# A change to a kernel

A Trainium2 kernel in Tile. Each change is traced through the code before it is run; then its result is given, and at the end why.

## The inputs

From the reference program:

~~~python
kernel_name = 'mk_conv_seq_d2_conv_nchw512_ba0c9a'
def setup_inputs(seed: int = 0):
    np.random.seed(seed)
    _w = jnp.asarray
    def _rec_inputs():
        import jax
        import jax.numpy as jnp
        _gk = jax.random.key(seed)
        x = -0.0003929 + 0.9999 * jax.random.normal(jax.random.fold_in(_gk, 1), (8, 512, 64, 64), jnp.float32)
        return x
    x = _rec_inputs()
    def _L0_conv_setup():
        import jax, jax.numpy as jnp
        import numpy as np
        B, C, H, W = (8, 512, 64, 64)
        K = 8
        def conv1x1(x, w, b):
            return jnp.einsum('bchw,oc->bohw', x, w) + b[None, :, None, None]
        def maxpool2x2(x):
            b, c, h, w = x.shape
            return x.reshape(b, c, h // 2, 2, w // 2, 2).max(axis=(3, 5))
        key = jax.random.key(seed)
        ks = jax.random.split(key, 9)
        Cqk, Cv = (C // K, C // 2)
        sc = lambda fan_in: 1.0 / np.sqrt(fan_in)
        return {'x': jax.random.normal(ks[0], (B, C, H, W), jnp.float32), 'Wf': jax.random.normal(ks[1], (Cqk, C), jnp.float32) * sc(C), 'bf': jnp.zeros((Cqk,), jnp.float32), 'Wg': jax.random.normal(ks[2], (Cqk, C), jnp.float32) * sc(C), 'bg': jnp.zeros((Cqk,), jnp.float32), 'Wh': jax.random.normal(ks[3], (Cv, C), jnp.float32) * sc(C), 'bh': jnp.zeros((Cv,), jnp.float32), 'Wv': jax.random.normal(ks[4], (C, Cv), jnp.float32) * sc(Cv), 'bv': jnp.zeros((C,), jnp.float32), 'gamma': jnp.float32(0.5)}
    _L0_conv_all = _L0_conv_setup()
    _L0_conv_in = {k: v for k, v in _L0_conv_all.items() if k in ('Wf', 'bf', 'Wg', 'bg', 'Wh', 'bh', 'Wv', 'bv', 'gamma', )}
    del _L0_conv_all
    def _L1_conv_setup():
        import jax, jax.numpy as jnp
        import numpy as np
        PARAM = 10.0
        EPS = 1e-10
        def delu(x):
            return PARAM * jax.nn.relu(x) + jnp.exp(PARAM * jnp.minimum(x, 0.0))
        key = jax.random.key(seed)
        ks = jax.random.split(key, 8)
        B, C, H, W = (8, 512, 64, 64)
        d = C // 8
        x = jax.random.normal(ks[0], (B, C, H, W), dtype=jnp.float32)
        wq = jax.random.normal(ks[1], (d, C), dtype=jnp.float32) * 0.02
        bq = jnp.zeros((d,), dtype=jnp.float32)
        wk = jax.random.normal(ks[2], (d, C), dtype=jnp.float32) * 0.02
        bk = jnp.zeros((d,), dtype=jnp.float32)
        wv = jax.random.normal(ks[3], (C, C), dtype=jnp.float32) * 0.02
        bv = jnp.zeros((C,), dtype=jnp.float32)
        gamma = jnp.zeros((1,), dtype=jnp.float32) + 0.5
        return {'x': x, 'wq': wq, 'bq': bq, 'wk': wk, 'bk': bk, 'wv': wv, 'bv': bv, 'gamma': gamma}
    _L1_conv_all = _L1_conv_setup()
    _L1_conv_in = {k: v for k, v in _L1_conv_all.items() if k in ('wq', 'bq', 'wk', 'bk', 'wv', 'bv', 'gamma', )}
    del _L1_conv_all
    return {
        "x": x,
        "L0_conv_Wf": _L0_conv_in["Wf"],
        "L0_conv_bf": _L0_conv_in["bf"],
        "L0_conv_Wg": _L0_conv_in["Wg"],
        "L0_conv_bg": _L0_conv_in["bg"],
        "L0_conv_Wh": _L0_conv_in["Wh"],
        "L0_conv_bh": _L0_conv_in["bh"],
        "L0_conv_Wv": _L0_conv_in["Wv"],
        "L0_conv_bv": _L0_conv_in["bv"],
        "L0_conv_gamma": _L0_conv_in["gamma"],
        "L1_conv_wq": _L1_conv_in["wq"],
        "L1_conv_bq": _L1_conv_in["bq"],
        "L1_conv_wk": _L1_conv_in["wk"],
        "L1_conv_bk": _L1_conv_in["bk"],
        "L1_conv_wv": _L1_conv_in["wv"],
        "L1_conv_bv": _L1_conv_in["bv"],
        "L1_conv_gamma": _L1_conv_in["gamma"],
    }
~~~

## The kernel

This version passes the check below. Parts that the changes do not touch are left out, as marked.

~~~python
from contextlib import ExitStack
import concourse.bass as bass
import concourse.tile as tile
from concourse import mybir
from concourse._compat import with_exitstack
from concourse.masks import make_identity
F32 = mybir.dt.float32
U16 = mybir.dt.uint16
AF = mybir.ActivationFunctionType
ALU = mybir.AluOpType
AX = mybir.AxisListType
PARAM = 10.0
EPS = 1e-10
P = 128
QP = 32
CH = 512
# ... lines 17 to 39 left out
):
    nc = tc.nc
    B, C, H, W = x.shape
    N = H * W
    D = WfT.shape[1]
    CV = WhT.shape[1]
    KT = C // P
    VT = CV // P
    NCHUNK = N // CH
    M = N // 4
    MT = M // P
    NT = CH // P
    TOTAL = B * NCHUNK
    HN = CH // 2
    xr = x.rearrange("b (k p) h w -> b p k (h w)", p=P)
# ... lines 55 to 70 stand in the diff
    w_kqk = const.tile([P, KT, 3 * D], F32, name="w_kqk")
    b_kq = const.tile([P, 2], F32, name="b_kq")
    b_v1 = const.tile([P, C], F32, name="b_v1")
    g1 = const.tile([P, 1], F32, name="g1")
    ident = const.tile([P, P], F32, name="ident")
    make_identity(nc, ident)
    two = const.tile([P, D], F32, name="two")
    nc.gpsimd.tensor_tensor(two, ident[:, 0:D], ident[:, D : 2 * D], ALU.add)
    ones = const.tile([P, P], F32, name="ones")
    nc.gpsimd.memset(ones, 1.0)
    kk = const.tile([P, CH], F32, name="kk")
    kb = const.tile([P, P], F32, name="kb")
    nc.gpsimd.memset(kb, 0.0)
    gb_v0 = const.tile([P, KT], F32, name="gb_v0")
    b10_kq = const.tile([P, 2], F32, name="b10_kq")
    def winograd_weights(name, a11, a12, a21, a22, shape):
        t = const.tile([P, 4] + shape, F32, name=name)
        s1, s2, s3, s4 = (t[:, i] for i in range(4))
        def form():
            nc.vector.tensor_tensor(s1, a21, a22, ALU.add)
            nc.vector.tensor_tensor(s2, s1, a11, ALU.subtract)
# ... lines 92 to 103 stand in the diff
    def load_late():
        nc.sync.dma_start(out=w_v, in_=WvT.rearrange("(k p) o -> p k o", p=P))
        nc.sync.dma_start(out=b_v0, in_=bv0.rearrange("(k p) -> p k", p=P))
        nc.sync.dma_start(out=g0, in_=gamma0.to_broadcast([P, 1]))
        nc.sync.dma_start(out=w_kqk[:, :, 0:D], in_=wkT.rearrange("(k p) o -> p k o", p=P))
        nc.sync.dma_start(out=w_kqk[:, :, D : 2 * D], in_=wqT.rearrange("(k p) o -> p k o", p=P))
        nc.sync.dma_start(out=w_kqk[:, :, 2 * D : 3 * D], in_=wkT.rearrange("(k p) o -> p k o", p=P))
        for e in range(2):
            nc.sync.dma_start(out=b_kq[e * D : (e + 1) * D, e : e + 1], in_=bk.rearrange("(p o) -> p o", o=1))
# ... lines 113 to 123 left out
    chk = const.tile([P, 2, TOTAL], F32, name="chk")
    def half(e):
        return slice(e * D, (e + 1) * D)
    def run(ctx, general):
        xa = ctx.enter_context(tc.tile_pool(name="xa", bufs=1))
# ... lines 129 to 135 stand in the diff
        temp = ctx.enter_context(tc.tile_pool(name="temp", bufs=7))
# ... lines 137 to 147 stand in the diff
        x_a, x_b = {}, {}
        def load_a(a):
            b, j = divmod(a, NCHUNK)
            if a == LEAD - 2:
                x_a[a] = xb.tile([P, KT, CH], F32, tag="xb", name=f"xa_{a}")
            elif a < LEAD - 2 and a % 3 < 2:
                if a == 0:
                    x_a["early"] = work1.tile([P, 2, KT, CH], F32, tag="E", name="x_early")
                x_a[a] = x_a["early"][:, a % 3]
            else:
                x_a[a] = xa.tile([P, KT, CH], F32, tag="xa", name=f"xa_{a}")
            if a == 0:
# ... lines 160 to 166 stand in the diff
            return TOTAL - NCHUNK <= s < TOTAL - 1
        def load_b(s):
            b, j = divmod(s, NCHUNK)
            if waits(s - 1) and s % 2:
                x_b[s] = xa.tile([P, KT, CH], F32, tag="xa", name=f"xb_{s}")
            else:
# ... lines 173 to 180 stand in the diff
            nc.vector.tensor_reduce(
                dst.rearrange("p (a b) -> p a b", b=W // 2),
                src.rearrange("p (a r b c) -> p a b r c", r=2, b=W // 2, c=2),
                AX.XY, ALU.max,
            )
        def image_of(a):
            b, j = divmod(a, NCHUNK)
            if j == 0 and b not in st:
                st[b] = {
                    "g": image.tile([P, MT // 2, P], F32, tag="g", name=f"g_{b}"),
                    "vT": image.tile([P, MT, CV], F32, tag="vT", name=f"vT_{b}"),
                    "ks": image.tile([P, NCHUNK], F32, tag="ks", name=f"ks_{b}"),
# ... lines 193 to 278 stand in the diff
            w = w.rearrange("p (h v n) -> p h v n", h=2, v=VT)
            nc.scalar.copy(w, vps[a].bitcast(U16).rearrange("p v (n h) -> p h v n", h=2))
        def turn_v(a):
            u = work1.tile([P, 2 * NT, P], U16, tag="u0", name=f"uv_{a}")[:, 0 : 2 * VT, :]
            turned_halves["v", a] = u
            nc.sync.dma_start_transpose(out=u, in_=halves["v", a])
        def join_v(a):
            b, j = divmod(a, NCHUNK)
            v = st[b]["vT"][:, j, :].bitcast(U16).rearrange("p (v c h) -> p h v c", v=VT, h=2)
            nc.scalar.copy(v, turned_halves["v", a].rearrange("p (h v) c -> p h v c", h=2))
# ... lines 289 to 294 left out
        def sums_of_v(b):
# ... lines 296 to 299 left out
            s1, s2, s3, s4 = (
                work1.tile([P, hm, P], F32, tag=f"S{i}", name=f"S{i}_{b}") for i in range(1, 5)
            )
            nc.gpsimd.tensor_tensor(s1, a21, a22, ALU.add)
            nc.gpsimd.tensor_tensor(s2, s1, a11, ALU.subtract)
            nc.gpsimd.tensor_tensor(s4, a12, s2, ALU.subtract)
            nc.gpsimd.tensor_tensor(s3, a11, a21, ALU.subtract)
# ... lines 307 to 313 stand in the diff
                es[s] = work1.tile([P, MT, CH], F32, tag="E", name=f"E_{s}")
            for e in range(2):
                nc.scalar.activation(es[s][:, 2 * i + e, :], sc[e], AF.Exp)
        def weigh_general(s, t):
            g = st[s // NCHUNK]["g"]
            sc = [bank(f"s_{s}_{t}_{e}") for e in range(2)]
            for e in range(2):
                nc.tensor.matmul(
                    sc[e], fs[s][half(e), bass.ts(t, P)], g[half(e), :, :], start=True, stop=True
# ... lines 323 to 328 left out
            if t == 0:
                es[s] = work1.tile([P, MT, CH], F32, tag="E", name=f"E_{s}")
# ... lines 331 to 338 left out
        def weigh_two(s, i):
# ... lines 340 to 352 left out
        def total(s):
# ... lines 354 to 358 left out
            for i in range(NT):
                nc.tensor.matmul(
                    pt[bass.ts(i, QP), :], ones[:, 0:QP], sums[s][:, 0, bass.ts(i, P)],
                    start=True, stop=True,
                )
        def invert(s):
            if by_quarters(s):
                rq[s] = work1.tile([P, P], F32, tag="rq", name=f"rq_{s}")
            else:
                rq[s] = rtots[s] = bank(f"rtot_{s}")
            nc.vector.reciprocal(rq[s], totals[s])
# ... lines 370 to 376 stand in the diff
            for i in range(NT):
                row = ident[:, i * QP : i * QP + 1].to_broadcast([P, P])
# ... lines 379 to 387 stand in the diff
            nc.scalar.activation(pt, rq[s], AF.Copy, accum_out=chk[:, 1, s : s + 1])
        def block(s, i, j):
            return es[s][:, bass.ts(i, MT // 2), bass.ts(j, HN)]
        def normalize_block(s, i, j):
            b = block(s, i, j)
            r = rtots[s][:, bass.ts(j, HN)].unsqueeze(1).to_broadcast([P, MT // 2, HN])
            nc.vector.tensor_tensor(b, b, r, ALU.mult)
        def sums_of_e(s, i):
            if i == 1:
                te[s] = {1: block(s, 0, 0), 2: block(s, 1, 0), 3: block(s, 1, 1)}
# ... lines 398 to 405 left out
            else:
                te[s][4] = blocks(f"T4_{s}", "T4")
                nc.vector.tensor_tensor(te[s][4], te[s][6], block(s, 1, 0), ALU.subtract)
        def attend(s, at, ts):
            v7, hm, m = st[s // NCHUNK]["v7"], MT // 2, {}
            def product(i):
                m[i] = bank(f"M{i}_{s}")[:, 0:HN]
                for k in range(hm):
                    nc.tensor.matmul(
                        m[i], v7[i][:, k, :], te[s][i][:, k, :], start=(k == 0), stop=(k == hm - 1)
                    )
# ... lines 417 to 424 stand in the diff
                m["u2"] = m["m1"][:, HN:CH]
# ... lines 426 to 433 stand in the diff
                o, u3 = os_[s], m["u3"][:, 0:HN]
                nc.vector.tensor_tensor(u3, m["u2"], m[7], ALU.add)
                nc.vector.tensor_tensor(o[:, 1, HN:CH], u3, m[5], ALU.add)
            def out_4():
                o, u3 = os_[s], m["u3"][:, 0:HN]
                nc.vector.tensor_tensor(o[:, 1, 0:HN], u3, m[4], ALU.subtract)
                nc.vector.tensor_tensor(to[s][:, 1], o[:, 1, HN:CH], to[s][:, 0], ALU.subtract)
                nc.vector.tensor_tensor(to[s][:, 2], o[:, 1, HN:CH], o[:, 0, HN:CH], ALU.subtract)
                nc.vector.tensor_tensor(to[s][:, 3], to[s][:, 1], o[:, 1, 0:HN], ALU.subtract)
            outs = {2: out_2, 6: out_6, 5: out_5, 7: out_7, 4: out_4}
# ... lines 444 to 447 left out
        def project(s, at, t, t_store):
# ... lines 449 to 451 left out
            def product(i):
                o, u = os_[s], to[s]
                b = {
                    1: o[:, 0, 0:HN], 2: o[:, 1, 0:HN], 3: o[:, 1, HN:CH],
                    4: u[:, 3], 5: u[:, 0], 6: u[:, 1], 7: u[:, 2],
                }[i]
                more = i in (6, 5, 3)
                if not more:
                    m[i] = bank(f"N{i}_{s}").rearrange("p (k n) -> p k n", k=2)
                a = m[1] if more else m[i]
                for k in range(2):
                    nc.tensor.matmul(
                        a[:, k, :], w_v7[i][:, bass.ts(k, P)], b, start=not more and k == 0,
                        stop=True, skip_group_check=more or k > 0,
                    )
# ... lines 467 to 474 left out
            def add(ij, i, op):
                nc.vector.tensor_tensor(of_x(*ij), of_x(*ij), m[i], op)
# ... lines 477 to 527 left out
            u = work1.tile([P, 2 * NT, P], U16, tag="u2", name=f"uk_{s}")
# ... lines 529 to 570 left out
        def gather(s, at, t, t_out):
            b, j = divmod(s, NCHUNK)
            G, m = st[b]["G"], {}
            def product():
                pg = m["pg"] = bank(f"pg_{s}")
                for t in range(NT):
                    nc.tensor.matmul(
                        pg[half(t % 2), :], kTs[s][:, t, :], xTs[s][:, t, :],
                        start=(t < 2), stop=(t >= NT - 2),
                    )
# ... lines 581 to 609 left out
        def turn_G_now(b, at, t):
            s = st[b]
            def product():
                pt = bank(f"pGT_{b}").rearrange("p (k d) -> p k d", d=P)[:, :, 0:D]
                for k in range(KT):
                    nc.tensor.matmul(
                        pt[:, k, :], s["G"][:, bass.ts(k, P)], two, start=True, stop=True
                    )
                gT = s["gT"] = work1.tile([P, KT, D], F32, tag="gT", name=f"gT_{b}")
                nc.scalar.mul(gT, pt, g1)
# ... lines 620 to 644 left out
        def make_KV(b, at, t, t_out):
            s = st[b]
            hc = C // 2
            def product():
                pkv = s["pkv"] = bank(f"pkv_{b}")
                for k in range(KT):
                    for h in range(2):
                        nc.tensor.matmul(
                            pkv[half(h), 0:hc], s["gT"][:, k, :], s["w_v1"][:, k, bass.ts(h, hc)],
                            start=(k == 0), stop=(k == KT - 1),
                        )
            def out():
                kv = s["kv"] = work1.tile([P, C], F32, tag="kv", name=f"kv_{b}")
                for h in range(2):
                    c = bass.ts(h, hc)
                    nc.vector.scalar_tensor_tensor(
                        kv[half(h), c], b_v1[half(h), c], s["ksum"][half(h)], s["pkv"][half(h), 0:hc],
                        ALU.mult, ALU.add,
                    )
                nc.gpsimd.tensor_copy(kv[half(1), 0:hc], kv[half(0), 0:hc])
                nc.vector.tensor_copy(kv[half(0), hc:C], kv[half(1), hc:C])
            at(t, product)
            at(t_out, out)
# ... lines 668 to 674 stand in the diff
                        qq[pair][:, bass.ts(i, P)], start=True, stop=True,
                    )
            def inversion():
                rd = work1.tile([P, P], F32, tag="rq", name=f"rq_pd_{pair}")
                nc.vector.reciprocal(rd, m["pd"])
                d = rows.tile([2 * NT, P], F32, tag="rn", name=f"rn_{pair}_row")
                nc.sync.dma_start(out=d, in_=rd[0 : P : QP // 2, :])
                rn = m["rn"] = scratch(f"rn_{pair}")
                for e in range(2):
                    row = d.rearrange("(i e) n -> e i n", e=2)[e : e + 1]
                    nc.sync.dma_start(
                        out=rn[half(e)].rearrange("p (i n) -> p i n", n=P),
                        in_=row.to_broadcast([D, NT, P]),
                    )
            def out():
                nc.vector.tensor_tensor(qq[pair], qq[pair], m["rn"], ALU.mult)
            at(t, product)
            at(t_invert, inversion)
            at(t_out, out)
        def finish(pair, ks, at, t, t_out):
            b, jp = divmod(pair, NCHUNK // 2)
            m = {}
            def product():
                kv = st[b]["kv"]
# ... lines 699 to 705 stand in the diff
                        )
                        nc.scalar.copy(y[:, i, e, :], pa)
            def out():
                nc.gpsimd.dma_start(
                    out=outr[b, :, ks[0] : ks[0] + 2, bass.ts(jp, 2 * CH)],
                    in_=m["y"].rearrange("p k e n -> p k (e n)"), accum_op=ALU.add,
                )
            at(t, product)
            if t_out is None:
                late["out"] = out
            else:
                at(t_out, out)
        def place(s, *tiles):
            b, j = divmod(s, NCHUNK)
            x_last[s] = []
            for t in tiles:
                k, n = len(x_last[s]), t.shape[1]
                nc.sync.dma_start(out=t, in_=outr[b, :, k : k + n, bass.ts(j, CH)])
# ... lines 724 to 730 stand in the diff
            ))
        def place_half(s, *tags):
            place(s, *(work1.tile([P, 2, CH], F32, tag=t, name=f"x1_{s}_{t}") for t in tags))
        def place_two(s):
            e = work1.tile([P, MT, CH], F32, tag="E", name=f"x1_{s}")
            place(s, e[:, 0:KT, :])
            place(s + 1, e[:, KT:MT, :])
        def divisors(pair):
            if "d" not in late:
                late["d"] = bank("d").rearrange("p (i t e) -> p i t e", t=NT, e=2)[:, 0 : NCHUNK // 2]
# ... lines 741 to 745 left out
        def invert_divisors(n):
            if n == 0:
                late["rd"] = small.tile([P, NCHUNK // 2, NT, 2], F32, tag="rd", name="rd")
# ... lines 749 to 761 left out
        def finish_last(pair, k):
            b, jp = divmod(pair, NCHUNK // 2)
            for e in range(2):
                pa = bank(f"pa_{pair}_{k}_{e}")
# ... lines 766 to 784 left out
        def step(s):
            here, after = 0 <= s < TOTAL, 0 <= s + 1 < TOTAL
            a = s + LEAD
            b, j = divmod(s, NCHUNK)
            b_c = b - 1
# ... lines 790 to 795 stand in the diff
                at(0.5, load_b, s)
            if TOTAL - NCHUNK <= s < TOTAL - 1:
                at(24.9, load_b, s + 1)
            if 0 <= a and a + 2 < LEAD:
                at(0.0, load_a, a + 2)
            if LEAD <= a + 1 < TOTAL:
                at(38.5, load_a, a + 1)
            if c_here and here and j == 0:
# ... lines 804 to 815 stand in the diff
            if 0 <= s - 1 < TOTAL:
                late_k = waits(s - 1)
                if late_k:
# ... lines 819 to 822 left out
                elif here:
# ... lines 824 to 842 left out
            if c_here and here and j == 0:
                at(3.6 if a < TOTAL else 0.2, start_kb, b_c)
                if a < TOTAL:
# ... lines 846 to 848 left out
                if a >= TOTAL:
                    make_KV(b_c, at, 21.4, 24.2)
            if s == TOTAL - NCHUNK:
                at(8.0, late["out"])
            if c_here and here and j == 1 and a <= TOTAL:
                make_KV(b_c, at, 5.5, 5.55)
            if c_here and here and j == 0:
                normalize(pair, at, 17.87 if a < TOTAL else 12.65, 22.6 if a < TOTAL else 13.7, 38.6)
            if c_here and here and j % 2 == 1 and j < NCHUNK - 1:
                normalize(pair + 1, at, 16.15 if a <= TOTAL else 12.65, 22.6 if a <= TOTAL else 13.7, 38.6)
            if c_here and here and j % 2 == 1:
                cover = a == TOTAL
# ... lines 861 to 876 stand in the diff
                    at(18.7, turn_v, a - 1)
                    at(32.0, join_v, a - 1)
# ... lines 879 to 887 stand in the diff
                if here:
                    at(5.7, weigh_two, n, 0)
                    at(7.5, weigh_two, n, 2)
                    for m, t in ((2, 9.3), (4, 10.6), (6, 11.8), (8, 13.1)):
                        at(t, sum_of_e, n, m)
# ... lines 893 to 899 stand in the diff
                    t, t_invert = 19.55, 19.6
                else:
# ... lines 902 to 915 stand in the diff
                at(36.0, sums_of_e, n, 2)
            if here:
                project(s, at, 24.8, 37.6)
                if not waits(s):
                    at(35.0, features, s)
                    if s < TOTAL - 1:
# ... lines 922 to 937 left out
            first = TOTAL - NCHUNK
# ... lines 939 to 948 left out
            if s == TOTAL:
# ... lines 950 to 968 left out
                for i, p in enumerate(pairs):
# ... lines 970 to 974 left out
                    for h in range(2):
                        at(8.5 + 4 * i + 2 * h, store_last, p, h)
# ... lines 977 to 985 stand in the diff
            step(s)
    ENGINES = {
# ... lines 988 to 990 left out
    with ExitStack() as stack, tc.manual_schedule(engines=ENGINES):
        run(stack, general=False)
    least = const.tile([P, 1], F32, name="least")
    good = const.tile([P, 2 * TOTAL], F32, name="good")
    nc.vector.tensor_scalar(good, chk.rearrange("p c s -> p (c s)"), SAFE, None, ALU.is_lt)
    nc.vector.tensor_reduce(least, good, AX.X, ALU.min)
    with tc.tile_pool(name="row", bufs=1, space=bass.MemoryType.PSUM) as last:
# ... lines 998 to 1036 left out
~~~

## The check

Each version is built for the chip and then run in the instruction-level simulator with its race detector on. The run must end, and the outputs must be finite and agree with the reference within bounds. A version can fail by a data race, a semaphore race, a deadlock, NaN or inf, wrong values, a read of memory that it has not written, or a refusal by the build. The simulator fills memory that was never written with NaN and refuses most reads of bytes that still belong to an earlier tile. Tile gives a tile its slot at its first write; tiles of one tag take their slots in the order in which the code first writes them, while other ready work may be reordered; a deadlock over slots is found when the kernel is built.

## Change 1, to the kernel above

~~~diff
--- before.py
+++ after.py
@@ -55,16 +55,9 @@
     outr = out.rearrange("b (k p) h w -> b p k (h w)", p=P)
     wv1r = wvT.rearrange("(k p) o -> p k o", p=P)
     const = ctx.enter_context(tc.tile_pool(name="const", bufs=1))
-    w_fg = const.tile([P, KT, 2 * D], F32, name="w_fg")
-    nc.scalar.dma_start(out=w_fg[:, :, 0:D], in_=WfT.rearrange("(k p) o -> p k o", p=P))
-    nc.scalar.dma_start(out=w_fg[:, :, D : 2 * D], in_=WgT.rearrange("(k p) o -> p k o", p=P))
-    w_h = const.tile([P, KT, CV], F32, name="w_h")
-    nc.scalar.dma_start(out=w_h, in_=WhT.rearrange("(k p) o -> p k o", p=P))
+    w_p = const.tile([P, 20, P], F32, name="w_p")
     b_fg = const.tile([P, 1], F32, name="b_fg")
-    nc.scalar.dma_start(out=b_fg[0:D], in_=bf.rearrange("(p o) -> p o", o=1))
-    nc.scalar.dma_start(out=b_fg[D : 2 * D], in_=bg.rearrange("(p o) -> p o", o=1))
     b_h = const.tile([P, VT], F32, name="b_h")
-    nc.scalar.dma_start(out=b_h, in_=bh.rearrange("(k p) -> p k", p=P))
     w_v = const.tile([P, VT, C], F32, name="w_v")
     b_v0 = const.tile([P, KT], F32, name="b_v0")
     g0 = const.tile([P, 1], F32, name="g0")
@@ -92,12 +85,39 @@
             nc.vector.tensor_tensor(s3, a11, a21, ALU.subtract)
             nc.vector.tensor_tensor(s4, a12, s2, ALU.subtract)
         return {1: a11, 2: a12, 3: s4, 4: a22, 5: s1, 6: s2, 7: s3}, form
-    w_h7, form_w_h7 = winograd_weights(
-        "w_h7",
-        *(w_h[:, bass.ts(j, KT // 2), bass.ts(i, P)] for i in range(2) for j in range(2)),
-        [KT // 2, P],
-    )
-    form_w_h7()
+    def product_weights(w_fg, w_h, spare):
+        a = {(i, k): (w_fg if i == 0 else w_h)[:, k, (i - 1) * P * (i > 0) :][:, 0:P] for i in range(3) for k in range(KT)}
+        w = {p: w_p[:, p - 1, :] for p in range(1, 21)}
+        g, h, q, t, u = (spare[:, i, :] for i in range(5))
+        def add(out, x, y):
+            nc.vector.tensor_tensor(out, x, y, ALU.add)
+        def less(out, x, y):
+            nc.vector.tensor_tensor(out, x, y, ALU.subtract)
+        nc.scalar.copy(w[18], a[0, 3])
+        nc.scalar.copy(w[17], a[2, 1])
+        nc.scalar.copy(w[11], a[1, 3])
+        nc.scalar.mul(w[12], a[1, 1], -1.0)
+        add(h, a[0, 0], a[0, 2])
+        add(u, a[0, 1], a[0, 3])
+        add(w[8], a[1, 0], a[1, 2])
+        add(g, a[2, 0], a[2, 1])
+        less(w[20], w[8], h)
+        add(w[3], a[0, 3], w[20])
+        less(w[1], g, w[3])
+        less(w[2], w[8], g)
+        add(q, a[2, 1], a[2, 3])
+        less(w[4], w[3], q)
+        less(w[14], a[2, 2], w[2])
+        less(w[5], a[0, 2], w[2])
+        less(w[7], q, a[1, 3])
+        less(w[9], a[1, 2], a[1, 1])
+        less(w[6], w[9], a[0, 2])
+        less(t, a[1, 2], a[0, 2])
+        less(w[10], t, w[7])
+        less(w[13], a[0, 1], w[20])
+        less(w[16], a[2, 2], w[7])
+        less(w[19], a[2, 3], a[1, 3])
+        add(w[15], u, w[6])
     w_v7, form_w_v7 = winograd_weights(
         "w_v7", *(w_v[:, j, bass.ts(i, C // 2)] for i in range(2) for j in range(2)), [C // 2]
     )
@@ -129,7 +149,6 @@
         xb = ctx.enter_context(tc.tile_pool(name="xb", bufs=1))
         yc = ctx.enter_context(tc.tile_pool(name="yc", bufs=2))
         image = ctx.enter_context(tc.tile_pool(name="image", bufs=2))
-        fpool = ctx.enter_context(tc.tile_pool(name="fpool", bufs=9))
         qpool = ctx.enter_context(tc.tile_pool(name="qpool", bufs=5))
         work1 = ctx.enter_context(tc.tile_pool(name="work1", bufs=1))
         work = ctx.enter_context(tc.tile_pool(name="work", bufs=2))
@@ -137,11 +156,29 @@
         turned = ctx.enter_context(tc.tile_pool(name="turned", bufs=1))
         small = ctx.enter_context(tc.tile_pool(name="small", bufs=4))
         rows = ctx.enter_context(tc.tile_pool(name="rows", bufs=2, space=bass.MemoryType.DRAM))
-        psum = ctx.enter_context(tc.tile_pool(name="psum", bufs=8, space=bass.MemoryType.PSUM))
-        def bank(name):
-            return psum.tile([P, CH], F32, tag="m", name=name)
+        spilled = ctx.enter_context(tc.tile_pool(name="spilled", bufs=12, space=bass.MemoryType.DRAM))
+        psum = ctx.enter_context(tc.tile_pool(name="psum", bufs=1, space=bass.MemoryType.PSUM))
+        ring = {"next": 0, "wide": 0}
+        def bank(name, tag=None):
+            if tag is None:
+                tag = f"m{ring['next'] % ring['size']}"
+                ring["next"] += 1
+            return psum.tile([P, CH], F32, tag=tag, name=name)
+        def wide(name, i):
+            return bank(name, None if i < 4 or ring["size"] == 8 else f"m{i}")
         def scratch(name):
             return temp.tile([P, CH], F32, tag="t", name=name)
+        if not general:
+            w_fg = work1.tile([P, VT, CH], F32, tag="o", name="w_fg").rearrange("p v n -> p (v n)")
+            w_fg = w_fg[:, 0:CH].rearrange("p (k n) -> p k n", k=KT)
+            nc.scalar.dma_start(out=w_fg[:, :, 0:D], in_=WfT.rearrange("(k p) o -> p k o", p=P))
+            nc.scalar.dma_start(out=w_fg[:, :, D : 2 * D], in_=WgT.rearrange("(k p) o -> p k o", p=P))
+            w_h = work1.tile([P, 2, CH], F32, tag="r", name="w_h").rearrange("p i n -> p (i n)")
+            w_h = w_h.rearrange("p (k n) -> p k n", k=KT)
+            nc.scalar.dma_start(out=w_h, in_=WhT.rearrange("(k p) o -> p k o", p=P))
+            nc.scalar.dma_start(out=b_fg[0:D], in_=bf.rearrange("(p o) -> p o", o=1))
+            nc.scalar.dma_start(out=b_fg[D : 2 * D], in_=bg.rearrange("(p o) -> p o", o=1))
+            nc.scalar.dma_start(out=b_h, in_=bh.rearrange("(k p) -> p k", p=P))
         def blocks(name, tag):
             return work1.tile([P, 4, HN], F32, tag=tag, name=name)
         LEAD = NCHUNK + 1
@@ -160,7 +197,7 @@
                 for k in range(KT):
                     nc.sync.dma_start(out=x_a[a][:, k, :], in_=xr[b, :, k, bass.ts(j, CH)])
             else:
-                if a == 1:
+                if a == 1 and not general:
                     nc.gpsimd.tensor_copy(x_a[a][0:1, 0, 0:1], w_fg[0:1, 0, 2 * D - 1 : 2 * D])
                 nc.sync.dma_start(out=x_a[a], in_=xr[b, :, :, bass.ts(j, CH)])
         def waits(s):
@@ -173,8 +210,8 @@
                 x_b[s] = xb.tile([P, KT, CH], F32, tag="xb", name=f"xb_{s}")
             nc.sync.dma_start(out=x_b[s], in_=xr[b, :, :, bass.ts(j, CH)])
         st = {}
-        fgs, fs, vps = {}, {}, {}
-        th, hs, es, sums, totals, rq, rtots, te, os_, to = ({} for _ in range(10))
+        fs, vps, spills = {}, {}, {}
+        th, es, sums, totals, rq, rtots, te, os_, to = ({} for _ in range(9))
         pxs, x_last, stored, late = [], {}, {}, {}
         kTs, xTs, pks, qq, halves, turned_halves = ({} for _ in range(6))
         def pool(dst, src):
@@ -193,86 +230,145 @@
                     "G": image.tile([P, C], F32, tag="G", name=f"G_{b}"),
                 }
             return st[b]
-        def a_fg(a, at, t, t_f, t_g):
-            j = a % NCHUNK
-            def product():
-                fg = fgs[a] = bank(f"fg_{a}")
-                for k in range(KT):
-                    nc.tensor.matmul(
-                        fg, w_fg[:, k, :], x_a[a][:, k, :], start=(k == 0), stop=(k == KT - 1)
-                    )
+        B_SLOT = {
+            "v18": 0, "v14": 1, "v11": 2, "v8": 3, "v13": 4, "v19": 5,
+            "v12": 6, "v10": 7, "v21": 8, "v16": 9, "v20": 10, "v17": 11,
+        }
+        B_SUMS = (
+            ("v18", "b00", "b31", ALU.subtract), ("v14", "b00", "b01", ALU.add),
+            ("v8", "b01", "b21", ALU.subtract), ("v11", "b00", "v8", ALU.add),
+            ("v20", "b01", "b31", ALU.add), ("v20", "b11", "v20", ALU.subtract),
+            ("v17", "b00", "b10", ALU.subtract), ("v10", "b20", "v17", ALU.subtract),
+            ("v13", "b31", "v10", ALU.add), ("v19", "b30", "b31", ALU.add),
+            ("v12", "v8", "v10", ALU.subtract), ("v21", "b20", "v11", ALU.subtract),
+            ("v16", "b11", "v12", ALU.subtract), ("v17", "b30", "v17", ALU.add),
+        )
+        OPERAND = {
+            1: "b00", 2: "v11", 3: "v18", 4: "b31", 5: "v8", 6: "v12", 7: "v13", 8: "v14", 9: "v21",
+            10: "v10", 11: "v19", 12: "v16", 13: "b11", 14: "b21", 15: "b10", 16: "b20", 17: "v20",
+            18: "v17", 19: "v17", 20: "v20",
+        }
+        CHAIN = {
+            1: "A", 2: "A", 5: "A", 6: "A", 9: "A", 15: "A", 18: "A",
+            3: "B", 4: "B", 7: "B", 10: "B", 12: "B",
+            8: "C", 13: "C", 20: "C",
+            14: "E", 17: "E",
+            11: "D", 16: "D", 19: "D",
+        }
+        HEADS = {1: "m4", 3: "m5", 8: "m6", 14: "m7", 11: "m7"}
+        def parity(t, r):
+            return t.rearrange("p (y r w) -> p r y w", r=2, w=W)[:, r]
+        def a_conv(a, at, here):
+            b, j = divmod(a, NCHUNK)
+            v, slots, chains, acc = {}, {}, {}, {}
+            def rows_of(t):
+                return t.rearrange("p (y w) -> p y w", w=W)
+            def operand(name):
+                if name not in v:
+                    if name[0] == "b":
+                        v[name] = parity(x_a[a][:, int(name[1]), :], int(name[2]))
+                    else:
+                        t, i = divmod(B_SLOT[name], 2)
+                        if s_early and a % 2:
+                            t, i = B_SLOT[name] // 4, B_SLOT[name] % 4
+                            if t not in slots:
+                                slots[t] = blocks(f"v{t}_{a}", f"T{t + 1}")
+                        elif t not in slots:
+                            slots[t] = work1.tile([P, 2, HN], F32, tag=f"B{t}", name=f"v{t}_{a}")
+                        v[name] = rows_of(slots[t][:, i, :])
+                return v[name]
+            s_early = a < LEAD - 1
+            def sums(first, last):
+                for i, (to_, x, y, op) in enumerate(B_SUMS[first:last]):
+                    e = nc.vector if s_early and first == 0 else nc.gpsimd
+                    e.tensor_tensor(operand(to_), operand(x), operand(y), op)
+            def product(p):
+                c = CHAIN[p]
+                if p in HEADS:
+                    chains[c] = bank(f"{c}_{a}", HEADS[p])[:, 0:HN]
+                nc.tensor.matmul(
+                    rows_of(chains[c]), w_p[:, p - 1, :], operand(OPERAND[p]), start=p in HEADS,
+                    stop=True, skip_group_check=True,
+                )
+            def h(r, n):
+                return acc["h"][:, n, r - 1, :]
+            def into(to_, c, op):
+                nc.vector.tensor_tensor(to_, to_, chains[c], op)
+            def first_20():
+                acc["h"] = work1.tile([P, 2, VT, HN], F32, tag="h", name=f"h_{a}")
+                nc.scalar.activation(h(2, 0), chains["A"], AF.Identity, bias=b_h[:, 1:2])
+            def first_01():
+                acc["fg"] = scratch(f"fg_{a}")[:, 0:HN]
+                nc.scalar.copy(acc["fg"], chains["B"])
+            def first_11_21():
+                for r in (1, 2):
+                    nc.scalar.activation(h(r, 1), chains["C"], AF.Identity, bias=b_h[:, r - 1 : r])
+            def first_10():
+                nc.scalar.activation(h(1, 0), chains["D"], AF.Identity, bias=b_h[:, 0:1])
+            def last_01():
+                nc.vector.scalar_tensor_tensor(
+                    acc["fg"], chains["C"], b_fg, acc["fg"], ALU.add, ALU.subtract
+                )
             def out_g():
-                gp = work1.tile([P, P], F32, tag="gp", name=f"gp_{a}")
-                pool(gp[D : 2 * D, :], fgs[a][D : 2 * D, :])
-                nc.vector.tensor_scalar(
-                    image_of(a)["g"][half(j % 2), j // 2, :], gp[D : 2 * D, :], b_fg[D : 2 * D],
-                    None, ALU.add,
+                g = acc["fg"]
+                up = slice(D, 2 * D)
+                nc.vector.scalar_tensor_tensor(
+                    g[up], chains["A"][up], b_fg[up], acc["fg"][up], ALU.add, ALU.max
+                )
+                g = g.rearrange("p (n c) -> p c n", c=2)
+                nc.vector.tensor_tensor(
+                    image_of(a)["g"][half(j % 2), j // 2, :], g[up, 0], g[up, 1], ALU.max
                 )
             def out_f():
-                fg = fgs[a]
-                f = fs[a] = fpool.tile([P, CH], F32, tag="f", name=f"f_{a}")
-                for e in range(2):
-                    nc.scalar.activation(f[half(e)], fg[0:D], AF.Identity, bias=b_fg[0:D])
-            at(t, product)
-            at(t_f, out_f)
-            at(t_g, out_g)
-        def a_h(a, at, t_sums, t, t_out_3, t_pool):
-            hk = KT // 2
-            def sums_of_x():
-                b11, b12, b21, b22 = (
-                    x_a[a][:, bass.ts(i, hk), bass.ts(j, HN)] for i in range(2) for j in range(2)
-                )
-                ta, tb = blocks(f"tha_{a}", "T2"), blocks(f"thb_{a}", "T3")
-                t1, t2, t3, t4 = (u[:, bass.ts(i, hk), :] for u in (ta, tb) for i in range(2))
-                nc.gpsimd.tensor_tensor(t1, b12, b11, ALU.subtract)
-                nc.gpsimd.tensor_tensor(t2, b22, t1, ALU.subtract)
-                nc.gpsimd.tensor_tensor(t3, b22, b12, ALU.subtract)
-                nc.gpsimd.tensor_tensor(t4, t2, b21, ALU.subtract)
-                th[a] = {1: b11, 2: b21, 3: b22, 4: t4, 5: t1, 6: t2, 7: t3}
-            m = {}
-            def product(i):
-                m[i] = bank(f"H{i}_{a}")[:, 0:HN]
-                for k in range(hk):
-                    nc.tensor.matmul(
-                        m[i], w_h7[i][:, k, :], th[a][i][:, k, :], start=(k == 0), stop=(k == hk - 1)
-                    )
-            def copy_1():
-                u = m["m1"] = scratch(f"h1_{a}")
-                nc.scalar.copy(u[:, 0:HN], m[1])
-            def out_1():
-                h = hs[a] = blocks(f"h_{a}", "T4").rearrange("p (v j) n -> p v (j n)", v=VT)
-                nc.vector.tensor_tensor(h[:, 0, 0:HN], m["m1"][:, 0:HN], m[2], ALU.add)
-            def out_2():
-                h, u, w = hs[a], m["m1"], scratch(f"h2_{a}")
-                u2, u3 = u[:, HN:CH], w[:, 0:HN]
-                nc.vector.tensor_tensor(u2, u[:, 0:HN], m[6], ALU.add)
-                nc.vector.tensor_tensor(h[:, 0, HN:CH], u2, m[5], ALU.add)
-                nc.vector.tensor_tensor(h[:, 0, HN:CH], h[:, 0, HN:CH], m[3], ALU.add)
-                m["u2"], m["u3"] = u2, u3
-            def out_3():
-                h, u2, u3 = hs[a], m["u2"], m["u3"]
-                nc.vector.tensor_tensor(u3, u2, m[7], ALU.add)
-                nc.vector.tensor_tensor(h[:, 1, HN:CH], u3, m[5], ALU.add)
-                nc.vector.tensor_tensor(h[:, 1, 0:HN], u3, m[4], ALU.subtract)
+                f = acc["f"] = scratch(f"fs_{a}")
+                nc.scalar.activation(
+                    parity(f[0:D], 0), rows_of(chains["A"][0:D]), AF.Identity, bias=b_fg[0:D]
+                )
+                nc.scalar.copy(parity(f[0:D], 1), rows_of(acc["fg"][0:D]))
+                spills[a] = f
             def out_pool():
                 vp = vps[a] = work1.tile([P, VT, P], F32, tag="vp", name=f"vp_{a}")
-                for v in range(VT):
-                    pool(vp[:, v, :], hs[a][:, v, :])
-            at(t_sums, sums_of_x)
-            for i, n in ((1, 0), (2, 2), (3, 3), (6, 5), (5, 6), (7, 7), (4, 8)):
-                at(t + 0.86 * n, product, i)
-            at(t + 2.0, copy_1)
-            at(t + 4.45, out_1)
-            at(t + 6.1, out_2)
-            at(t_out_3, out_3)
-            if t_pool is None:
-                late["pool", a] = out_pool
+                m = scratch(f"hm_{a}").rearrange("p (v n) -> p v n", v=VT)
+                nc.vector.tensor_tensor(m, acc["h"][:, 0], acc["h"][:, 1], ALU.max)
+                m = m.rearrange("p v (n c) -> p c v n", c=2)
+                nc.vector.tensor_tensor(vp, m[:, 0], m[:, 1], ALU.max)
+            if s_early:
+                at(0.0, sums, 0, 4)
             else:
-                at(t_pool, out_pool)
-        def bias_v(a):
-            for v in range(VT):
-                vp = vps[a][:, v, :]
-                nc.scalar.activation(vp, vp, AF.Identity, bias=b_h[:, v : v + 1])
+                at(3.7, sums, 0, 4)
+            at(3.8, sums, 4, 14)
+            for i, (t, ps) in enumerate((
+                (17.87, (1, 3, 8)), (19.5, (2, 4, 14, 17)), (21.3, (5, 7, 11)), (28.3, (6, 10)),
+                (30.0, (9, 12, 13, 20)), (33.0, (16, 19, 15, 18)),
+            )):
+                for n, p in enumerate(ps):
+                    at(t + 0.01 * n, product, p)
+            at(18.0, first_20)
+            at(18.02, first_01)
+            at(18.04, first_11_21)
+            at(19.9, lambda: into(h(2, 1), "A", ALU.subtract))
+            at(19.91, lambda: into(h(2, 1), "B", ALU.subtract))
+            at(19.92, lambda: into(h(2, 1), "E", ALU.add))
+            at(22.6, lambda: into(acc["fg"], "A", ALU.add))
+            at(22.62, lambda: into(h(2, 0), "B", ALU.add))
+            at(23.6, first_10)
+            at(29.3, lambda: into(h(1, 1), "A", ALU.subtract))
+            at(29.32, lambda: into(h(1, 0), "B", ALU.add))
+            at(32.0, lambda: into(h(1, 0), "A", ALU.add))
+            at(32.02, lambda: into(h(1, 1), "B", ALU.subtract))
+            at(32.1, last_01)
+            at(33.5, lambda: into(h(2, 0), "D", ALU.add))
+            at(33.56, out_g)
+            at(34.2, out_f)
+            at(38.4, out_pool)
+        def store_f(a):
+            d = fs[a] = spilled.tile([D, CH], F32, tag="f", name=f"fd_{a}")
+            nc.sync.dma_start(out=d, in_=spills.pop(a)[0:D])
+        def load_f(n):
+            f = work1.tile([P, CH], F32, tag="f", name=f"f_{n}")
+            for e in range(2):
+                nc.sync.dma_start(out=f[half(e)], in_=fs[n])
+            fs[n] = f
         def split_v(a):
             w = work1.tile([P, 2, CH], U16, tag="w0", name=f"wv_{a}").rearrange("p h n -> p (h n)")
             w = halves["v", a] = w[:, 0 : 2 * CV]
@@ -307,7 +403,7 @@
             st[b]["v7"] = {1: a11, 2: a12, 3: s4, 4: a22, 5: s1, 6: s2, 7: s3}
         def weigh(s, i):
             g = st[s // NCHUNK]["g"]
-            sc = [bank(f"s_{s}_{i}_{e}") for e in range(2)]
+            sc = [wide(f"s_{s}_{i}_{e}", 2 * i + e) for e in range(2)]
             for e in range(2):
                 nc.tensor.matmul(sc[e], g[half(e), i, :], fs[s][half(e), :], start=True, stop=True)
             if i == 0:
@@ -370,7 +466,7 @@
         def spread_inverses(s):
             d = rows.tile([NT, P], F32, tag="rd", name=f"rd_{s}")
             nc.sync.dma_start(out=d, in_=rq[s][0:P:QP, :])
-            u = rtots[s] = scratch(f"rb_{s}")
+            u = rtots[s] = work1.tile([P, CH], F32, tag="rb", name=f"rb_{s}")
             nc.sync.dma_start(out=u, in_=d.rearrange("(o i) n -> o (i n)", o=1).to_broadcast([P, CH]))
         def spread_now(s):
             rtots[s] = bank(f"rtot_{s}")
@@ -379,9 +475,6 @@
                 nc.tensor.matmul(
                     rtots[s][:, bass.ts(i, P)], row, rq[s], start=True, stop=True
                 )
-        def keep_inverses(s):
-            u, rtots[s] = rtots[s], bank(f"rtot_{s}")
-            nc.scalar.copy(rtots[s], u)
         def look(s):
             pt = totals[s]
             nc.scalar.activation(pt, pt, AF.Copy, accum_out=chk[:, 0, s : s + 1])
@@ -417,8 +510,11 @@
                 if i == 1:
                     m["m1"] = scratch(f"m1_{s}")
                     nc.scalar.copy(m["m1"][:, 0:HN], m[1])
+                if i == 3:
+                    os_[s] = work1.tile([P, VT, CH], F32, tag="o", name=f"o_{s}")
+                    nc.scalar.copy(os_[s][:, 0, HN:CH], m[3])
             def out_2():
-                o = os_[s] = work1.tile([P, VT, CH], F32, tag="o", name=f"o_{s}")
+                o = os_[s]
                 nc.vector.tensor_tensor(o[:, 0, 0:HN], m["m1"][:, 0:HN], m[2], ALU.add)
             def out_6():
                 m["u3"] = scratch(f"u3_{s}")
@@ -426,8 +522,8 @@
                 nc.vector.tensor_tensor(m["u2"], m["m1"][:, 0:HN], m[6], ALU.add)
             def out_5():
                 o = os_[s]
-                nc.vector.tensor_tensor(o[:, 0, HN:CH], m["u2"], m[5], ALU.add)
-                nc.vector.tensor_tensor(o[:, 0, HN:CH], o[:, 0, HN:CH], m[3], ALU.add)
+                nc.vector.tensor_tensor(o[:, 0, HN:CH], o[:, 0, HN:CH], m["u2"], ALU.add)
+                nc.vector.tensor_tensor(o[:, 0, HN:CH], o[:, 0, HN:CH], m[5], ALU.add)
                 to[s] = blocks(f"to_{s}", "T1")
                 nc.vector.tensor_tensor(to[s][:, 0], o[:, 0, HN:CH], o[:, 0, 0:HN], ALU.subtract)
             def out_7():
@@ -668,7 +764,7 @@
         def normalize(pair, at, t, t_invert, t_out):
             m = {}
             def product():
-                pd = m["pd"] = bank(f"pd_{pair}")[:, 0:P]
+                pd = m["pd"] = bank(f"pd_{pair}", "m4")[:, 0:P]
                 for i in range(NT):
                     nc.tensor.matmul(
                         pd[bass.ts(i, QP), :], kb[:, D - QP // 2 : D + QP // 2],
@@ -699,7 +795,7 @@
                 y = m["y"] = yc.tile([P, 2, 2, CH], F32, tag="y", name=f"y_{pair}_{ks[0]}")
                 for i, k in enumerate(ks):
                     for e in range(2):
-                        pa = bank(f"pa_{pair}_{k}_{e}")
+                        pa = wide(f"pa_{pair}_{k}_{e}", 2 * k + e)
                         hf = half(1 - e)
                         nc.tensor.matmul(
                             pa, kv[hf, bass.ts(k, P)], qq[pair][hf, :], start=True, stop=True
@@ -724,7 +820,11 @@
                 stored.setdefault(s, []).append((t, k, n))
                 x_last[s] += [t[:, i, :] for i in range(n)]
         def place_first(s):
-            place(s, *(fpool.tile([P, 1, CH], F32, tag="f", name=f"x1_{s}_{k}") for k in range(KT)))
+            place(s, *(
+                work1.tile([P, 2, HN], F32, tag=f"B{k}", name=f"x1_{s}_{k}").rearrange(
+                    "p (o i) n -> p o (i n)", o=1
+                ) for k in range(KT)
+            ))
         def place_small(s, tag):
             place(s, *(
                 work1.tile([P, 1, CH], F32, tag=f"{tag}{k}", name=f"x1_{s}_{k}") for k in range(KT)
@@ -790,6 +890,7 @@
             c_here = 0 <= b_c < B
             pair = (b_c * NCHUNK + j) // 2
             work = []
+            ring["size"] = 4 if a < TOTAL else 8
             def at(t, fn, *args):
                 work.append((t, len(work), fn, args))
             if here and s <= TOTAL - NCHUNK:
@@ -804,12 +905,11 @@
                 at(0.6, load_wv1, b_c)
             if here:
                 ts = {
-                    1: (0.0, None), 2: (1.7, 3.5), 3: (3.9, None), 6: (14.4, 16.1), 5: (16.2, 20.5),
+                    1: (0.0, None), 2: (1.7, 4.0), 3: (3.9, None), 6: (14.4, 16.1), 5: (16.2, 20.5),
                     7: (17.9, 21.8), 4: (19.6, 22.5),
                 }
                 if s == 0:
                     ts.update({5: (4.0, 4.6), 6: (4.1, 4.5), 7: (4.2, 4.7), 4: (4.3, 4.8)})
-                    at(0.2, late["pool", LEAD - 1])
                 attend(s, at, ts)
                 at(-0.6, sums_of_e, s, 3)
                 at(0.3, sums_of_e, s, 4)
@@ -861,16 +961,15 @@
                 finish(pair, (0, 1), at, 21.4 if cover else 9.2, 24.9 if cover else 22.6)
                 finish(pair, (2, 3), at, 32.4 if cover else 10.9, None if cover else 22.7)
             if 0 <= a < TOTAL:
-                a_h(
-                    a, at, 19.7, 29.1, 38.2 if here else 36.9,
-                    None if s in (-2, -1) else 38.4 if here else 37.8,
-                )
-                a_fg(a, at, 21.3, 28.35 if here and j == 0 else 26.0, 29.0 if s == -1 else 24.8)
+                a_conv(a, at, here)
+                at(36.95, store_f, a)
+            if 0 <= s + 2 < TOTAL and s >= -1:
+                at(10.0, load_f, s + 2)
+            if s == -2:
+                at(20.0, load_f, 0)
             if 0 <= a - 1 < TOTAL:
                 early = a == NCHUNK
-                at(25.0 if early else 18.5, bias_v, a - 1)
                 if early:
-                    at(24.87, late["pool", a - 1])
                     at(29.2, a_turn, a - 1)
                 else:
                     at(18.6, split_v, a - 1)
@@ -879,9 +978,9 @@
                 if a % NCHUNK == 0:
                     at(29.25 if early else 39.0, sums_of_v, (a - 1) // NCHUNK)
             if s == -2:
-                at(31.2, weigh_two, 0, 0)
-                at(31.3, weigh_two, 0, 2)
-                for m, t in ((2, 33.6), (4, 33.7), (6, 35.3), (8, 35.4)):
+                at(34.3, weigh_two, 0, 0)
+                at(34.4, weigh_two, 0, 2)
+                for m, t in ((2, 34.5), (4, 34.6), (6, 35.3), (8, 35.4)):
                     at(t, sum_of_e, 0, m)
             if after:
                 n = s + 1
@@ -893,7 +992,7 @@
                 if not here:
                     t, t_invert = 24.85, 24.86
                 elif s == 0:
-                    t, t_invert = 25.7, 25.75
+                    t, t_invert = 24.75, 24.76
                 elif a == TOTAL:
                     t, t_invert = 21.2, 22.6
                 elif a > TOTAL and s % 2 == 0:
@@ -902,14 +1001,13 @@
                     t, t_invert = 16.1 if j % 2 == 1 and c_here else 17.85, 18.0
                 at(t, total, n)
                 at(t_invert, invert, n)
-                if n < 2:
-                    at(27.4 if n else 29.15, spread_now, n)
+                if n < 1:
+                    at(29.15, spread_now, n)
                 elif by_quarters(n):
-                    at(18.01, spread_inverses, n)
-                    at(23.0, keep_inverses, n)
+                    at(t_invert + 0.01, spread_inverses, n)
                 if not general:
-                    at(28.4 if t_invert > 22 else 21.5, look, n)
-                ts = {0: (29.2, 29.3, 33.5, 33.52), 1: (27.45, 27.5, 28.7, 29.2)}
+                    at(26.0 if t_invert > 22 else 21.5, look, n)
+                ts = {0: (29.2, 29.3, 33.5, 33.52), 1: (29.35, 29.4, 31.7, 31.8)}
                 for i, t in zip((1, 0, 3, 2), ts.get(n, (24.3, 26.0, 27.3, 29.2))):
                     at(t, normalize_block, n, i // 2, i % 2)
                 at(33.6, sums_of_e, n, 1)
@@ -977,9 +1075,11 @@
             for _, _, fn, args in sorted(work, key=lambda w: w[:2]):
                 fn(*args)
         if not general:
+            ring["size"] = 8
             busy = bank("busy")[:, 0:P]
             for _ in range(18):
                 nc.tensor.matmul(busy, ones, ones, start=True, stop=True)
+            product_weights(w_fg, w_h, work1.tile([P, 2, P * 4], F32, tag="T1", name="spare").rearrange("p i n -> p (i n)").rearrange("p (i n) -> p i n", n=P))
         load_a(0)
         load_a(1)
         for s in range(-LEAD, TOTAL + 1):
~~~

### Trace

**1. Hunks in order.**
- The constants `w_fg`, `w_h` and `w_h7` go. `w_p` [P, 20, P] comes in, filled by `product_weights`.
- `fpool` goes. A DRAM pool `spilled` (12 bufs) comes in. PSUM becomes eight tags `m0`..`m7` of one buffer each, with a `ring` and `wide`. `w_fg` and `w_h` now sit in tags "o" and "r".
- The `load_a` copy is guarded by `not general`, and `fgs` and `hs` go.
- `a_fg` and `a_h` become `a_conv`: 20 products, chains A to E in m4 to m7. `store_f` and `load_f` are new.
- `weigh` and `finish` use `wide`. `rb` moves to `work1`, and `keep_inverses` goes.
- `attend` copies m[3] into `o`.
- `pd` is fixed to "m4". `place_first` uses tags B0..B3. Several times move.

**2. Is the 20-product scheme algebraically right?** After the 19.5 group, h(2,1) is P8-(P1+P2)-(P3+P4)+(P14+P17). P1..P4 sum to w8(b00+b01-b21)-g(b01-b21)-q·b31, so P8 minus that leaves w8·b21+g·b01-g·b21+q·b31. P14 turns the b21 part into a22·b21, and P17 gives a21·b11 and removes a21(b01+b31). The result is a20b01+a21b11+a22b21+a23b31, as required.

h(2,0) = P1+(P3+P4+P7)+(P11+P16+P19) reduces to row 2 on column 0.

The fg odd part, C-(P3+P1+P2+P5) with C=P8+P13+P20, reduces to a00b01+a01b11+a02b21+a03b31. The full chain A gives a00b00+a01b10+a02b20+a03b30.

h(1,0) takes D at 23.6 (P11 only), B at 29.32 (through P10) and A at 32.0 (through P9). h(1,1) takes C (P8), A at 29.3 (through P6) and B at 32.02 (through P12). Both reduce correctly. The snapshots fall between the product groups, so the values are right.

**3. Do the accumulations keep their bits?** `start=p in HEADS` clears only at 1, 3, 8, 14 and 11; the others add. The Trainium skill's PSUM page says a start clears a whole bank in the written quadrants, and each chain has its own bank. E and D share m7, but E's last read is `at(19.92, ...)` and D's head comes at 21.32 as a new tile. VectorE reads at most one PSUM tensor in `last_01`, `out_g` and `into`.

**4. Are the operands written before they are read?** The in-place `v20` and `v17` are formed in list order: `v10` reads b00-b10 before `v17` becomes b30+b00-b10, and products 18 and 19 follow. The twelve slots fill B0..B5, or T1..T3 for odd early `a`. For a=7 these end at 33.0, before the `weigh_two` at 34.3. In `general`, `w_fg` is unbound, but `if a == 1 and not general` keeps it from being named.

**5. Does f survive the spill?** Step s stores a=s+9 at 36.95 and loads n=s+2 at 10.0. About seven or eight DRAM tiles are live, against 12. f_0 loads in step -2 at 20.0 and is read at 34.3; f_1 loads in step -1 at 10.0 and is read in step 0 at 5.7; f_2 loads at 10.0 after that. The single "f" slot suffices.

**6. Attention and placement.** `os_[s]` is now made by product 3 at 3.9, and `out_2` moved from 3.5 to 4.0, so the tile exists. `out_5` adds u2 and m[5] to the copied m[3], the same sum. `place_first` views [P, 2, 256] as [P, 1, 512]. `vps[7]` is written at 38.4 of step -2, before `a_turn` at 29.2 of step -1.

**7. Space.** The constants lose 10 KiB and gain 10 KiB per partition. `fpool` frees 18 KiB and `gp` 0.5 KiB; B0..B5, `h`, `rb` and `f` take 12+4+2+2=20 KiB. Growth is about 1.5 KiB. The total cannot be formed. PSUM is eight banks exactly.

**8. Who else holds m4 when A's head comes?** In steps -1 and below, nobody. `weigh` and `finish` use m4..m7 at 7.5 and 10.9, and their readers follow at once.

From s=8 (j=0, b_c=0, a=17<64) `normalize(pair, at, 17.87, 22.6, 38.6)` runs. Its `product` takes `bank(f"pd_{pair}", "m4")` at 17.87, and it was appended before `a_conv`, so pd is first on that tie. Then `product(1)` opens A on `HEADS[1]`="m4" at 17.87. With one buffer, A's first write waits until pd's last reader, `nc.vector.reciprocal(rd, m["pd"])` at 22.6.

**9. Can that reciprocal be reached?** In written order VectorE first meets `at(19.9, lambda: into(h(2, 1), "A", ...))`, which needs P1 and P2 on TensorE. P1 waits for pd's release, and the release needs the reciprocal behind that instruction. ScalarE adds a second loop: `rd` uses tag "rq", whose tile rq_n must first be read by `look` at 21.5, and that sits behind `first_20` at 18.0, a reader of A. At odd j, pd is at 16.15 and its inversion again at 22.6: the same pattern.

**10. Could reordering untie it?** The reciprocal depends on pd and on the rq slot, and `look` on totals and rq; none depends on A by data. A free scheduler could lift both forward. The block, however, is `tc.manual_schedule(engines=ENGINES)`, fed by calls sorted on their times, which reads as fixed engine order. ENGINES' body is left out. With fixed order the cycle is certain at s=8.

**11. Other ring holders.** In size 4, `project` holds N1, N2, N4 and N7; its releases are left out. `late["d"]` is a long-held bank on a strict rotation; its callers are left out too.

**12. Weighing.** Values, written bits and the spill hold up. The pd/A clash on m4 is the earliest fault: a slot cycle if the engines keep written order, only a stall if ready work moves ahead. The forecast is a deadlock found at the build, with passing a serious alternative.

Verdict before the run: it deadlocks (chance of passing: 42 in 100).

### Result

The version deadlocked.

~~~text
DeadlockException: Deadlock detected!
Tile A_17_3304 (needed by I-3305, InstMatmult from kernel.py::289) is waiting for a slot of tag 'm4' of pool 'psum' (bufs=1); all of that tag's slots are held by pd_0_3299.
If the tiles on a line above must be live at the same time, raise bufs= for their tag or give some of them another tag.
  line 1133, in kernel: with tile.TileContext(nc) as tc:
~~~

## Trying a fix

Steps 8 and 9 already found this. `A_17` is the first tile of chain A at s=8, and `pd_0`, pair 0's divisor tile, holds the one buffer of `m4`; I-3305 is product 1. A repair must place `pd`'s reciprocal before A's readers and before `rq_n` is written, at odd j too.

~~~diff
--- before.py
+++ after.py
@@ -762,5 +762,5 @@
             at(t, product)
             at(t_out, out)
-        def normalize(pair, at, t, t_invert, t_out):
+        def normalize(pair, at, t, t_invert, t_spread, t_out):
             m = {}
             def product():
@@ -776,4 +776,7 @@
                 d = rows.tile([2 * NT, P], F32, tag="rn", name=f"rn_{pair}_row")
                 nc.sync.dma_start(out=d, in_=rd[0 : P : QP // 2, :])
+                m["d"] = d
+            def spread():
+                d = m["d"]
                 rn = m["rn"] = scratch(f"rn_{pair}")
                 for e in range(2):
@@ -787,4 +790,5 @@
             at(t, product)
             at(t_invert, inversion)
+            at(t_spread, spread)
             at(t_out, out)
         def finish(pair, ks, at, t, t_out):
@@ -954,7 +958,9 @@
                 make_KV(b_c, at, 5.5, 5.55)
             if c_here and here and j == 0:
-                normalize(pair, at, 17.87 if a < TOTAL else 12.65, 22.6 if a < TOTAL else 13.7, 38.6)
+                ts_n = (17.87, 17.87, 22.6) if a < TOTAL else (12.65, 13.7, 13.7)
+                normalize(pair, at, *ts_n, 38.6)
             if c_here and here and j % 2 == 1 and j < NCHUNK - 1:
-                normalize(pair + 1, at, 16.15 if a <= TOTAL else 12.65, 22.6 if a <= TOTAL else 13.7, 38.6)
+                ts_n = (16.15, 16.15, 22.6) if a <= TOTAL else (12.65, 13.7, 13.7)
+                normalize(pair + 1, at, *ts_n, 38.6)
             if c_here and here and j % 2 == 1:
                 cover = a == TOTAL
~~~

The reciprocal and the DMA of its rows now directly follow `pd`'s product, ahead of product 1 and of `rq_n` at 18.0, so `m4` and `rq` are both released without waiting on chain A. The scratch tile `rn` is still taken at 22.6, so the count of `temp` is unchanged. `rq_n` now waits for a short DMA. The left-out users of the four-bank ring may hide a second deadlock; passing is more likely than not. Chance of passing: 68 in 100.

The patched version passed the check.

The patched version passed, so the m4 cycle is gone and no second deadlock lay behind it; it was not run on a chip. The patch cures the fault and gives up only the late placing of the reciprocal and its row DMA. That `rq_n` "must" follow the reciprocal rests on `by_quarters`, whose body is left out: the loop exists only where it holds. Nor is an earlier reciprocal the only possible repair of the `m4` cycle: a bank for `pd` that no chain uses would also keep `A_17` from waiting for it; that was not tried. The odd-`j` hunk and the split-off `spread` were not tested alone.

## Why change 1 failed

The rule comes from the message and the code: with one slot per tag, the new tile's first write waits for the old tile's last reader, so that reader must not itself wait, by data or by its engine's order, for the new tile. Before the change, `psum` gave all banks one tag `m` with `bufs=8` and there was no chain A, so no product at 17.87 was bound to the slot that `pd` held until the reciprocal at 22.6.

On a chip. The build stops while the instructions are being ordered, so no program exists and nothing reaches a chip.

The trace in hindsight. The forecast was right. Steps 8 and 9 decide the case and hold.

Step 9's second loop, through tag "rq", rests on `by_quarters`, whose body is left out; the message does not report it. Step 10 rested on the unprinted ENGINES body, and the result settles that doubt: ready work was not lifted out of the cycle. Step 7 could not form a total. Step 11 left the ring holders open; the patched version passes with `project` and `divisors` unchanged, so neither blocks there.

To carry over. When a tag's buffers are cut under a manual schedule, list every user of the tag by its time, and check that no reader of the old tile waits, by data or by its engine's order, for the new tile's first write or for anything that waits behind that write.
